# A change to a kernel

A Trainium2 kernel in raw Bass. Each change is traced through the code before it is run; then its result is given, and at the end why.

## The inputs

From the reference program:

~~~python
kernel_name = 'mk_conv_seq_d4_conv_nhwc512_r4_7338f1'
~~~

The reference program's inputs, by name, type and shape:

~~~text
x: float32 [8, 32, 32, 128]
L0_conv_gn_scale: float32 [128]
L0_conv_gn_bias: float32 [128]
L0_conv_w_qkv: float32 [128, 384]
L0_conv_w_out: float32 [128, 128]
L0_conv_b_out: float32 [128]
L1_conv_t: float32 [8]
L1_conv_gn_scale: float32 [128]
L1_conv_gn_bias: float32 [128]
L1_conv_w_qkv: float32 [128, 384]
L1_conv_b_qkv: float32 [384]
L1_conv_w_out: float32 [128, 128]
L1_conv_b_out: float32 [128]
L2_conv_ln_g: float32 [128]
L2_conv_ln_b: float32 [128]
L2_conv_Wq: float32 [128, 128]
L2_conv_bq: float32 [128]
L2_conv_Wk: float32 [128, 128]
L2_conv_bk: float32 [128]
L2_conv_Wv: float32 [128, 128]
L2_conv_bv: float32 [128]
L2_conv_Wp: float32 [128, 128]
L2_conv_bp: float32 [128]
L3_conv_gamma: float32 [128]
L3_conv_beta: float32 [128]
L3_conv_wq: float32 [128, 128]
L3_conv_bq: float32 [128]
L3_conv_wk: float32 [128, 128]
L3_conv_bk: float32 [128]
L3_conv_wv: float32 [128, 128]
L3_conv_bv: float32 [128]
L3_conv_wp: float32 [128, 128]
L3_conv_bp: float32 [128]
~~~

## The kernel

This version passes the check below. Parts that the changes do not touch are left out, as marked.

~~~python
from contextlib import ExitStack
import numpy as np
import concourse.bass as bass
from concourse import mybir
P = 128
IMAGES, TOKENS, CHANNELS = 8, 1024, 128
HEADS, HD = 8, 16
GROUP = 4
KT = TOKENS // P
HALF = TOKENS // 2
QT = KT // 2
LAYERS_WITH_HEADS = 2
HEAD_STAGES = [(0, 0), (0, 1)] + [s for i in range(IMAGES - 2) for s in ((1, i), (0, i + 2))] + [(1, 6), (1, 7)]
# ... lines 14 to 17 left out
ROUNDS = ROUNDS_OF_STAGE * len(HEAD_STAGES)
SLOTS = KT * ROUNDS
TILES = GROUP * KT
PROB_RING = 3
WORK_BANKS = 3
SUMS = 8
# ... lines 24 to 28 left out
PARTS = 2
PARTS_RING = 3
STACK = HD * len(Q_PART)
SHIFT = 2
# ... lines 33 to 38 stand in the diff
AX_X = mybir.AxisListType.X
# ... lines 40 to 46 stand in the diff
COLUMNS = HALVES + SMALL
NORM = ("stats", "", "gn1", "", "gn2", "", "apply")
NORM_FAST = ("stats", "gn1", "gn2", "apply")
def half_of(name):
    return int(name[-1]) if name[-1] in "01" else 0
def kind_of(name):
    return name if name in ("gn1", "gn2") else name.rstrip("01")
class Plan:
    FIRST_TILES = 40
    def __init__(self):
        self.beats, self.head_beat, self.full_beat = [], {}, {}
        n = 0
        for g in range(len(HEAD_STAGES)):
# ... lines 60 to 62 left out
            for _ in range(KT * FULLS_AFTER.get(g, 0)):
# ... lines 64 to 68 left out
        self.head_index = {s: g for g, s in enumerate(HEAD_STAGES)}
# ... lines 70 to 73 left out
        self.narrow = {c for b, (kind, _) in enumerate(self.beats)
                       if kind == "full" or len(self.tiles.get(b, [])) < 4 for c in self.extra.get(b, []) if c[0] == "chunk" and c[1] in HALVES}
        self.order = self.first()
        for b in range(len(self.beats)):
# ... lines 78 to 84 stand in the diff
                item[0] == "chunk" and item[1] not in NO_BANK + SMALL and item not in self.narrow)
# ... lines 86 to 106 stand in the diff
        return self.head_beat[g, 0] + slot
    def f(self, k, t):
        return self.full_beat[KT * k] + t
    def chain(self, beat, layer, image, names):
        for n in names:
            for m in n.split("+") if n else ():
                self.put(beat, ("chunk", m, layer, image))
            beat += 1
        return beat
    def project(self, beat, layer, image, names):
        end = self.chain(beat, layer, image, names)
        if layer < LAYERS_WITH_HEADS:
            g = self.head_index[layer, image]
            at = {}
            for n in names:
                for m in n.split("+") if n else ():
                    at[m] = beat
                beat += 1
            for c, n in enumerate(SPLIT):
                self.put(at[n] + 1, ("write", g, c))
                for piece in {"k1": ("k0",), "q0": ("q0",), "q1": ("k1", "q1")}.get(n, ()):
                    self.put(at[n] + 4, ("read", g, piece))
            self.available[g] = at["q1"]
        return end
    def place_chunks(self):
        h, f, put = self.h, self.f, self.put
        one = list(PROJECTIONS)
        two = ["k0+k1+q0+q1", "v0+v1"]
        ln = ["up", "lnstats0", "lnstats1", "lnapply0", "lnapply1", "back"]
        ln_fast = ["up", "lnstats0+lnstats1", "lnapply0+lnapply1", "back"]
        last = IMAGES - 1
        for i in range(IMAGES):
            g0, g1 = self.head_index[0, i], self.head_index[1, i]
# ... lines 140 to 142 left out
            if i >= 2:
                at = h(g0 - 2, {2: 24, 3: 23, 4: 18}.get(i, 14))
                put(at - (12 if i == 2 else 5), ("load", i))
                at = self.chain(at, 0, i, ["in", "stats", "", "gn1", "", "gn2", ""])
# ... lines 147 to 171 left out
            up = ["up", *NORM]
# ... lines 173 to 179 left out
    def place_tiles(self):
        ready = [0] * len(HEAD_STAGES)
# ... lines 182 to 189 left out
        time, most, least = [0.0], [self.FIRST_TILES], [self.FIRST_TILES]
        for b, (kind, _) in enumerate(self.beats):
# ... lines 192 to 202 left out
        done, at = [float(self.FIRST_TILES)], 0
        while at < ends:
            low, high, low_at, high_at, to = -1.0, 1e9, at, at, at
            while to < ends and low <= high:
                to += 1
                span = time[to] - time[at]
                if (least[to] - done[at]) / span >= low:
                    if (least[to] - done[at]) / span > high:
                        to, slope = high_at, high
                        break
                    low, low_at = (least[to] - done[at]) / span, to
                if (most[to] - done[at]) / span <= high:
                    if (most[to] - done[at]) / span < low:
                        to, slope = low_at, low
                        break
                    high, high_at = (most[to] - done[at]) / span, to
            else:
                to, slope = low_at, low
# ... lines 221 to 223 left out
        at = {b: tiles[counts[b]:counts[b + 1]] for b in range(ends)}
# ... lines 225 to 229 left out
    def first(self):
        order = [("load", 0), ("constants",), ("load", 1), ("merge",)]
# ... lines 232 to 259 left out
    def beat(self, b):
        kind, n = self.beats[b]
        groups, extra = self.tiles_of(b), list(self.extra.get(b, []))
        kinds = [self.beats[a][0] if 0 <= a < len(self.beats) else None for a in range(b - 2, b + 3)]
        def take(count):
            taken = sum(groups[:count], [])
            del groups[:count]
            return taken
        if kind == "head":
            r, s = n // KT, n % KT
            first, second = kinds[1] == "full", kinds[0] == "full" and kinds[1] == "head"
            own = not first and not second
            pairs = [("pair", 2 * n), ("pair", 2 * n + 1)] if own else []
            values, ends = [], []
            if first:
                ends.append(("y", self.beats[b - 1][1] // 2))
            elif n > 0:
                values = [("values", n - 1, 0, 1), ("values", n - 1, 1, 1)]
# ... lines 278 to 282 left out
            chunk = any(c[0] == "chunk" and c[1] not in NO_BANK for c in extra)
# ... lines 284 to 293 left out
            for step in steps:
# ... lines 295 to 298 left out
                elif step == "V":
                    order += shifts
                    order += ([("values", n - 1, 0, 2)] if len(values) == 2 else values) + ends
                elif step == "U":
                    order += values[:1]
                    values = values[1:]
                elif step == "C":
                    order += extra
            order += sum(groups, [])
            if kinds[3] == "full":
                m = self.beats[b + 1][1]
                order += [("scores", m), ("values", n, 0, 2), ("outputs", r), ("scores", m + 1)]
                groups = self.tiles_of(b + 1)
                order += take(len(groups) - 2) + [("back", r)] + take(2)
# ... lines 313 to 316 left out
        order = [("turn", n)]
        if n % 2 and kinds[0] == "full":
            order.append(("y", m - 1))
        if not self.tiles.get(b):
# ... lines 321 to 341 left out
    def count(self):
        self.bank, self.before, held, n = {}, {}, {}, 0
        self.use, self.takes, self.chunks = {}, {}, []
        self.gn, self.ln, self.roots, self.tile_nth = {}, {}, {}, {}
        self.norms_before = {}
# ... lines 347 to 355 stand in the diff
        for c, follows in reversed(list(zip(on_tensor, on_tensor[1:]))):
            if (c[0] == "shift" or c[0] == "chunk" and c[1] in COLUMNS) and (
                    follows[0] == "values" or follows in self.by_columns):
                self.by_columns.add(c)
        for item in self.order:
# ... lines 361 to 364 left out
            if kind == "pair":
                self.rows_first[item] = 1 - rows
            if self.in_work(item):
                bank = n % WORK_BANKS
                n += 1
                self.bank[item], self.before[item] = bank, held.get(bank)
                held[bank] = item
            elif self.in_pairs(item):
                self.half[item] = ring % 2
                ring += 1
                self.pairs_before[item] = pairs_held.get(self.half[item])
                pairs_held[self.half[item]] = item
# ... lines 377 to 386 stand in the diff
                self.ln[item[2:]] = len(self.ln)
                self.norms_before[item[2:]] = len(self.gn)
            if kind == "chunk" and item[1] in ("gn2", "lnstats1"):
                self.roots[item[2:]] = len(self.roots)
        phase = []
        first = {}
        for b, (kind, n) in enumerate(self.beats):
            if kind == "head":
                phase.append(n)
                if b + 1 == len(self.beats) or self.beats[b + 1][0] == "full":
                    for u in phase:
                        first[u] = phase[0]
                    phase = []
        self.prob = {u: (u - first[u] + 2) % PROB_RING for u in first}
        for b, (kind, n) in enumerate(self.beats):
            if kind == "head":
                at = self.prob[n]
                self.probs_before["exp", n] = probs_held.get(at)
                probs_held[at] = ("values", n)
            else:
                if n % 2 == 0:
                    at = 2 - n // 2 % 2
                    self.probs_before["turn", n // 2] = probs_held.get(at)
                    probs_held[at] = ("pv", n // 2)
                if self.beats[b - 1][0] == "head":
                    start, before = n, probs_held.get(0)
                self.probs_before["f_exp", n] = before if n - start < 2 else ("turned", n - 2)
                probs_held[0] = ("turned", n)
        for item in self.order:
            if item[0] == "values" and item[1] % KT == 0 and item[2] == 0:
                self.outs_before["values", item[1] // KT], outs_held = outs_held, ("outputs", item[1] // KT)
            if item[0] == "pv" and item[2] == 0:
                self.outs_before["pv", item[1]], outs_held = outs_held, ("y", item[1])
        for item in self.order:
# ... lines 421 to 423 left out
            elif item[0] == "chunk" and item[1] == "lnapply0":
                use = ("ln", item[3])
            elif item[0] == "chunk" and item[1] == "up" and item[2] == 3:
                use = ("up", item[3])
            if use:
                self.tmp_before[use], tmp_held = tmp_held, use
    def taker(self, item):
        return "act" if item[0] == "chunk" and kind_of(item[1]) in TAKEN_BY_ACT else "dve"
def attention_blocks(nc, x, weights, vectors, averages, out):
    plan = Plan()
    with ExitStack() as ctx:
        def sb(name, shape, dt=F32):
            return ctx.enter_context(nc.sbuf_tensor(name, shape, dt))
        def psum(name, shape, dt=F32):
            return ctx.enter_context(nc.psum_tensor(name, shape, dt))
        def sem(name):
            return ctx.enter_context(nc.semaphore(name))
# ... lines 441 to 448 left out
        x0 = sb("x0", [P, 2, TOKENS])
        h1 = sb("h1", [P, 2, TOKENS])
        h = sb("h", [P, TOKENS])
        x2tok = sb("x2tok", [P, KT, CHANNELS])
        y2 = sb("y2", [P, 2, KT, CHANNELS])
        q_full = sb("q_full", [P, 2, PARTS, TOKENS], F32R)
# ... lines 455 to 462 stand in the diff
        o_inv = sb("o_inv", [P, HALF // 32])
        o_both = sb("o_both", [P, 2, HALF // 32, 32])
        oT = sb("oT", [P, HALF])
# ... lines 466 to 480 left out
        qs = q_stack[:, :].rearrange("p (i a h t) -> p i a h t", i=2, a=2, h=HEAD_PAIRS)
        ks = k_stack[:, :].rearrange("p (i h a t) -> p i a h t", i=2, a=2, h=HEAD_PAIRS)
# ... lines 483 to 492 left out
        def w_out(layer, g=0):
# ... lines 494 to 497 left out
        pairs = psum("pairs", [P, 2, 2, HALF])
        outs = psum("outs", [P, HALF])
        work = psum("work", [P, WORK_BANKS, HALF])
        k_scratch = nc.dram_tensor("k_scratch", [PARTS, HD, HEADS, 2, HALF], F32, kind="Internal").ap()
        q_scratch = nc.dram_tensor("q_scratch", [PARTS, HD, 2, HEADS, HALF], F32, kind="Internal").ap()
# ... lines 503 to 507 left out
        ones_ready = sem("ones_ready")
        zeros_ready = sem("zeros_ready")
# ... lines 510 to 518 left out
        taken_by = {n: sem(f"taken_by_{n}") for n in ("act", "dve")}
        gn_step = sem("gn_step")
        ln_step = sem("ln_step")
        rstd_ready = sem("rstd_ready")
# ... lines 523 to 528 stand in the diff
        tile_full = sem("tile_full")
        tile_max = sem("tile_max")
        max_ready = sem("max_ready")
        shift_hi = sem("shift_hi")
# ... lines 533 to 549 left out
        def taken(*chunk):
            item = chunk if chunk[0] == "shift" else ("chunk", *chunk)
            return taken_by[plan.taker(item)], plan.takes[item] + 1
        def bank_of(item):
            if item in plan.bank:
                return work[:, plan.bank[item], :]
            both = pairs[:, plan.half[item], :, :]
            return both[:, 0, :] if item[0] == "chunk" and item[1][-1] in "01" else both.rearrange("p a k -> p (a k)")
# ... lines 558 to 568 left out
            return y2[:, 1, :, :] if i == 1 else tmp[:, :, :]
        def image_at(tensor, i):
            return tensor[i].rearrange("(p j) c -> p j c", j=KT)
        def full_stage(n):
# ... lines 573 to 585 stand in the diff
            before = plan.tmp_before[use]
            if before is None:
                return None
            if before[0] == "load":
                return taken("in", 0, before[1])
# ... lines 591 to 596 stand in the diff
                def load(i):
                    if i >= 2:
# ... lines 599 to 606 stand in the diff
                    for part in range(PARTS):
                        to = k_scratch[part, :, :, half, :] if n == "k" else q_scratch[part, :, half, :, :]
                        to = to.rearrange("r h t -> h r t")
                        sp.dma_start(to, parts[:, at, part, :].bitcast(F32)).then_inc(parts_out[at], 16)
                def read(g, piece):
# ... lines 612 to 623 stand in the diff
                        for first, count in ((both, PARTS * HD), (again, HD)):
                            part = slice(ROWS * half + first, ROWS * half + first + count)
                            if n == "k":
                                rows = ks[part, g % 2, :, some, :].rearrange("r a m t -> r m (a t)")
                                heads = k_scratch.rearrange("b r (m h) a t -> h (b r) m (a t)", h=2)
                                heads = heads[half, 0:count, some, :]
                            else:
                                rows = qs[part, g % 2, at, :, :]
                                heads = q_scratch.rearrange("b r a (m h) t -> h a (b r) m t", h=2)[half, at, 0:count]
                            sp.dma_start(rows.bitcast(F32), heads).then_inc(stacked[piece], 16)
                def shift(r):
                    first, a, i = heads_of(r)
                    sp.wait_ge(*taken("shift", r))
                    for half in range(2):
                        for j in range(SHIFT):
                            at = ROWS * (half + 1) - SHIFT + j
                            row = qs[at:at + 1, i, a, first:first + GROUP // 2, :]
                            part = shift_parts[TILES // 4 * half:TILES // 4 * (half + 1), j, :]
                            sp.dma_start(row.rearrange("o h (n q) -> o (h n) q", n=QT).bitcast(F32),
                                         part.bitcast(F32)).then_inc(shift_in[r % 2], 16)
                def store(m):
# ... lines 645 to 649 left out
                    sp.wait_ge(f_y, m + 1)
                    sp.dma_start(image_at(out, i)[:, tiles, :], y2[:, i % 2, tiles, :]
                                 ).then_inc(y_stored[i % 2], 16)
                for item in plan.order:
# ... lines 654 to 656 left out
                    elif kind == "constants":
                        sp.dma_start(avg[:, :], averages).then_inc(averages_loaded, 16)
                        sp.dma_start(vec[:, :], vectors).then_inc(vectors_loaded, 16)
                        sp.dma_start(w[:, :], weights).then_inc(weights_loaded, 16)
                    elif kind == "merge":
                        sp.wait_ge(weights_loaded, 16)
                        columns = slice(12 * P, 16 * P)
                        for n in range(GROUP):
                            rows = slice(2 * HD * n, 2 * HD * n + HD)
                            to = w[2 * HD * n + HD:2 * HD * (n + 1), columns].rearrange("r (l g c) -> r l g c", l=2, g=2)
                            both = weights[rows, columns].rearrange("r (l g c) -> r l g c", l=2, g=2)
                            sp.dma_start(to[:, :, 0, :], both[:, :, 1, :]).then_inc(weights_merged, 16)
                    elif kind == "write":
                        write(*item[1:])
# ... lines 671 to 676 left out
                sp.wait_ge(y_stored[0], 16 * 2 * IMAGES // 2)
                sp.wait_ge(y_stored[1], 16 * (2 * (IMAGES // 2 - 1) + QT))
            @block.gpsimd
            def _(pool):
                def inverse_root(layer, i):
# ... lines 682 to 684 left out
                    else:
                        pool.wait_ge(*taken("gn2", layer, i))
                    nc.gpsimd.tensor_tensor(rstd[:, 0:n], var_eps[:, 0:n], minus_half[:, 0:n],
                                            ALU.pow).then_inc(rstd_ready, 1)
                def deviation(layer, i):
                    step0 = GN_STEPS * plan.gn[layer, i]
                    pool.wait_ge(*taken("gn1", layer, i))
                    nc.gpsimd.tensor_tensor(dev[:, :], mv[:, 0, 0:1], gmean[:, :], ALU.subtract
                                            ).then_inc(gn_step, 1)
                    pool.wait_ge(gn_step, step0 + 4)
                    nc.gpsimd.tensor_tensor(dev[:, :], dev[:, :], dev[:, :], ALU.mult).then_inc(gn_step, 1)
                    pool.wait_ge(gn_step, step0 + 5)
                    nc.gpsimd.tensor_tensor(var_in[:, :], dev[:, :], mv[:, 0, 1:2], ALU.add).then_inc(gn_step, 1)
                def scale_and_shift(layer, i):
                    step0 = GN_STEPS * plan.gn[layer, i]
# ... lines 700 to 702 left out
                    nc.gpsimd.tensor_tensor(gscale[:, :], rstd[:, 0:1], vec_of(layer, 0), ALU.mult
                                            ).then_inc(gn_step, 1)
                    pool.wait_ge(gn_step, step0 + 7)
                    nc.gpsimd.tensor_tensor(gshift[:, 0:1], gmean[:, :], gscale[:, :], ALU.mult
                                            ).then_inc(gn_step, 1)
                    pool.wait_ge(gn_step, step0 + 8)
                    nc.gpsimd.tensor_tensor(gshift[:, 1:2], vec_of(layer, 1), gshift[:, 0:1], ALU.subtract
                                            ).then_inc(gn_step, 1)
# ... lines 711 to 718 left out
                def add_bias(layer, i):
                    if layer == 2:
                        pool.wait_ge(ln_step, LN_STEPS * (plan.ln[layer, i] + 1))
                        to = x2tok[:, :, :]
                    else:
                        pool.wait_ge(*taken("up", 3, i))
                        to = y2[:, i % 2, :, :]
                    if plan.full_index[layer, i] == 0:
# ... lines 727 to 736 stand in the diff
                    if kind == "outputs":
                        scale_outputs(item[1])
                    if kind != "chunk":
                        continue
                    name, layer, i = item[1:]
                    if name == "gn1":
                        deviation(layer, i)
                    elif name in ("gn2", "lnstats1"):
# ... lines 745 to 757 stand in the diff
            def _(act):
                def chunk(item):
                    _, name, layer, i = item
                    kind, half = kind_of(name), half_of(name)
                    if kind == "apply":
# ... lines 763 to 769 stand in the diff
                    act.wait_ge(bank_full, plan.use[item] + 1)
                    if kind == "in":
                        last = nc.scalar.copy(x0[:, i % 2, :], bank)
                    elif kind == "up" and layer == 2:
# ... lines 774 to 776 left out
                    elif kind == "up":
                        if tmp_free(("up", i)):
                            act.wait_ge(*tmp_free(("up", i)))
                        last = nc.scalar.copy(tmp_columns, bank)
                    elif kind == "back":
                        last = nc.scalar.activation(h[:, :], bank, ACT.Identity,
                                                    bias=vec_of(layer, 1), scale=vec_of(layer, 0))
                    elif kind == "v" and layer < LAYERS_WITH_HEADS:
                        to = v_heads[:, plan.head_index[layer, i] % 2, tiles_of(half), 0:HEADS * (HD + 1)]
                        to = to.rearrange("p j (h d) -> p j h d", h=HEADS)[:, :, :, 0:HD]
                        last = nc.scalar.copy(to, by_token.rearrange("p j (h d) -> p j h d", h=HEADS))
# ... lines 788 to 802 stand in the diff
                    if r > 0:
                        act.wait_ge(shift_in[(r - 1) % 2], 16 * SHIFTS * ((r + 1) // 2))
                    nc.scalar.copy(shift_parts[:, 0, :], bank_of(("shift", r))[0:TILES // 2, 0:P]
                                   ).then_inc(shift_hi, 1)
                def probs_free(use):
                    before = plan.probs_before[use]
                    if before is None:
                        return
                    kind, n = before
                    if kind == "values":
# ... lines 813 to 817 left out
                def exp(t):
# ... lines 819 to 822 left out
                    nc.scalar.activation(probs[:, plan.prob[u], 2 * n:2 * n + 2, :],
                                         pairs[:, plan.half["pair", t], :, :], ACT.Exp,
                                         scale=HEAD_SCALE).then_inc(exp_done, 1)
                def full_exp(n):
                    act.wait_ge(f_max, n + 1)
                    probs_free(("f_exp", n))
                    nc.scalar.activation(p_full[:, n % 2, :], bank_of(("scores", n)), ACT.Exp,
                                         bias=neg_max1[:, n % SUMS:n % SUMS + 1],
                                         accum_out=sum1[:, n % SUMS:n % SUMS + 1]).then_inc(f_exp, 1)
                def full_copy(n):
# ... lines 833 to 836 left out
                    nc.scalar.copy(pT_full[m % 2][:, :, P * (n % 2):P * (n % 2 + 1)],
                                   bank_of(("turn", n)).rearrange("p (k q) -> p k q", q=P)).then_inc(f_copied, 1)
                act.wait_ge(exponents_ready, 1)
                nc.scalar.copy(neg_max1[:, :], minus_half[:, :])
                for item in plan.order:
                    kind = item[0]
                    if kind == "chunk":
                        chunk(item)
                    elif kind == "shift":
                        shift(item[1])
# ... lines 847 to 853 left out
            def _(dve):
                def chunk(item):
                    _, name, layer, i = item
                    kind, half = kind_of(name), half_of(name)
                    if (layer, i) in plan.gn:
                        step0 = GN_STEPS * plan.gn[layer, i]
                    if (layer, i) in plan.ln:
                        ln_step0 = LN_STEPS * plan.ln[layer, i]
                    if kind == "stats":
                        dve.wait_ge(*taken({0: "in", 1: "out1", 3: "up"}[layer], 0 if layer == 1 else layer, i))
                        if step0 > 0:
                            dve.wait_ge(gn_step, step0)
                        for t in range(2):
                            nc.vector.bn_stats(stats[:, t, :], normed_of(layer, i)[:, columns_of(t)]
                                               ).then_inc(gn_step, 1)
                        dve.wait_ge(gn_step, step0 + 2)
                        nc.vector.bn_aggr(mv[:, 0, :], stats[:, 0:2, :]).then_inc(gn_step, 1)
                    elif kind == "gn1":
                        dve.wait_ge(bank_full, plan.use[item] + 1)
                        nc.vector.tensor_copy(gmean[:, :], bank_of(item)[:, 0:1]).then_inc(taken_by["dve"], 1)
                    elif kind == "gn2":
# ... lines 875 to 880 stand in the diff
                            dve.wait_ge(gn_step, GN_STEPS * (plan.norms_before[layer, i] - 1) + 6)
                        for j in range(QT * half, QT * (half + 1)):
                            last = nc.vector.bn_stats(stats[:, j, :], x2tok[:, j, :])
                        last.then_inc(ln_step, 1)
# ... lines 885 to 889 left out
                        nc.vector.tensor_scalar(var_eps[:, tiles_of(half)], mv[:, tiles_of(half), 1],
                                                LN_EPS, None, ALU.add).then_inc(ln_step, 1)
                    elif kind == "lnapply":
# ... lines 893 to 896 left out
                        for j in range(QT * half, QT * (half + 1)):
                            last = nc.vector.tensor_scalar(tmp[:, j, :], x2tok[:, j, :], mv[:, j, 0:1],
                                                           rstd[:, j:j + 1], ALU.subtract, ALU.mult)
                        last.then_inc(ln_step, 1)
                    elif kind == "out":
                        x_of = x0 if layer == 0 else h1
                        dve.wait_ge(bank_full, plan.use[item] + 1)
                        if (layer, i, half) == (0, 0, 0):
                            dve.wait_ge(biases_ready, 1)
# ... lines 906 to 917 stand in the diff
                                            shift_parts[:, 0, :].bitcast(F32), ALU.subtract
                                            ).then_inc(taken_by["dve"], 1)
                def tile_maximum(r, n):
# ... lines 921 to 923 left out
                    nc.vector.tensor_reduce(part_max[:, r % 2, column:column + 1], bank_of(("tile", r, n)),
# ... lines 925 to 938 left out
                def turn_back(r):
                    dve.wait_ge(o_scaled, r + 1)
                    if r > ROUNDS_OF_STAGE:
                        last_out = ("out1", *HEAD_STAGES[r // ROUNDS_OF_STAGE - 1])
                        if r % 2:
                            last_out = ("out0", *HEAD_STAGES[r // ROUNDS_OF_STAGE])
                        dve.wait_ge(bank_full, plan.use["chunk", *last_out] + 1)
                    elif r % 2:
                        dve.wait_ge(bank_full, plan.use["chunk", "out0", *HEAD_STAGES[0]] + 1)
                    nc.vector.transpose(oT[:, :],
                                        o_both[:, r % 2, :, :].rearrange("p b c -> p (b c)")).then_inc(o_ready, 1)
                def full_max(n):
                    dve.wait_ge(f_scores, n + 1)
                    nc.vector.tensor_reduce(neg_max1[:, n % SUMS:n % SUMS + 1],
                                            bank_of(("scores", n)), AX_X, ALU.max, negate=True).then_inc(f_max, 1)
# ... lines 954 to 957 left out
                def full_output(m):
# ... lines 959 to 965 left out
                    for j in range(2):
                        n = 2 * m + j
                        t = n % KT
                        skip = x2tok[:, t, :] if layer == 2 else y2[:, i % 2, t, :]
                        last = nc.vector.scalar_tensor_tensor(
                            y2[:, i % 2, t, :], outs[:, P * j:P * (j + 1)],
# ... lines 972 to 978 stand in the diff
                    nc.vector.tensor_scalar(qbias[:, layer:layer + 1], vec_of(layer, 2), scale, None, ALU.mult
                                            ).then_inc(qbias_ready, 1)
                for item in plan.order:
                    kind = item[0]
                    if kind == "chunk":
                        chunk(item)
                    elif kind == "biases":
# ... lines 986 to 997 left out
                        nc.vector.tensor_tensor(obias[:, 1:2], outs[:, 0:1], vec_of(1, 4), ALU.add)
# ... lines 999 to 1001 left out
                        nc.vector.tensor_copy(turned_weights[:, 1, :], outs[:, 0:P])
                        nc.vector.tensor_copy(w_of(2, 2), outs[:, P:2 * P]).then_inc(products_kept, 1)
                        dve.wait_ge(products_ready, 1)
# ... lines 1005 to 1012 stand in the diff
                        turn_outputs(item[1])
                    elif kind == "back":
                        turn_back(item[1])
# ... lines 1016 to 1022 left out
            def _(pe):
                def wait_for_bank(item):
                    before = plan.before[item]
                    if before is None:
                        return
                    if before[0] == "tile":
                        pe.wait_ge(tile_max, plan.tile_nth[before] + 1)
                    elif before[0] == "shift":
                        pe.wait_ge(*taken(*before))
                    else:
                        pe.wait_ge(*taken(*before[1:]))
                def turn(bank, blocks, source):
                    for n, j in enumerate(blocks):
                        last = nc.tensor.transpose(bank[:, P * n:P * (n + 1)], source(j), ident)
                    return last
                def product(item, to, weights, moving):
                    if item not in plan.by_columns:
                        return nc.tensor.matmul(to, weights, moving, start=True, stop=True)
                    for n in range(P // 32):
                        some = slice(32 * n, 32 * (n + 1))
                        last = nc.tensor.matmul(to[some, :], weights[:, some], moving, start=True, stop=True)
                    return last
                def chunk(item):
                    _, name, layer, i = item
                    if name in NO_BANK:
                        return
                    kind, half = kind_of(name), half_of(name)
                    bank = bank_of(item)
                    if item in plan.bank:
# ... lines 1052 to 1054 left out
                    if kind == "in":
                        pe.wait_ge(image_loaded[i % 2], 16 * (i // 2 + 1))
                        last = turn(bank, range(KT), lambda j: loaded_image(i)[:, j, :])
                    elif kind == "up" and layer == 2:
                        pe.wait_ge(*taken("out1", 1, i))
                        last = turn(bank, range(KT), lambda j: h1[:, i % 2, P * j:P * (j + 1)])
# ... lines 1061 to 1066 left out
                    elif kind == "gn1":
                        pe.wait_ge(gn_step, GN_STEPS * plan.gn[layer, i] + 3)
                        last = product(item, bank[:, 0:1], group_avg[layer], mv[:, 0, 0:1])
                    elif kind == "gn2":
                        pe.wait_ge(gn_step, GN_STEPS * plan.gn[layer, i] + 6)
                        last = product(item, bank[:, 0:1], group_avg[layer], var_in[:, :])
                    elif kind in ("q", "k", "v"):
                        if layer == 2:
                            pe.wait_ge(*taken("back", 2, i))
# ... lines 1076 to 1091 left out
                    elif kind == "out":
                        pe.wait_ge(weights_merged, 16 * GROUP)
                        pe.wait_ge(o_ready, 2 * plan.head_index[layer, i] + half + 1)
                        last = product(item, bank, w_out(layer), oT[:, :])
                    last.then_inc(bank_full, 1)
                def shift(r):
                    wait_for_bank(("shift", r))
                    pe.wait_ge(max_ready, r + 1)
                    to = bank_of(("shift", r))[0:TILES // 2, 0:P]
# ... lines 1101 to 1105 left out
                def score_tile(r, n):
                    first, a, i = heads_of(r)
# ... lines 1108 to 1115 left out
                def wait_for_pairs(item):
                    before = plan.pairs_before[item]
                    if before is None:
                        return
                    if before[0] == "pair":
                        pe.wait_ge(exp_done, before[1] + 1)
                    elif before[0] == "scores":
                        pe.wait_ge(f_exp, before[1] + 1)
                    elif before[0] == "turn":
                        pe.wait_ge(f_copied, before[1] + 1)
                    else:
                        pe.wait_ge(*taken(*before[1:]))
                def pair(t):
                    u, n = t // 2, t % 2
                    r, key = u // KT, u % KT
                    first, a, i = heads_of(r)
# ... lines 1132 to 1134 left out
                    start = plan.rows_first["pair", t]
                    for half in (start, 1 - start):
                        rows = slice(ROWS * half, ROWS * (half + 1))
                        last = nc.tensor.matmul(pairs[:, plan.half["pair", t], half, :],
                                                ks[rows, i, key // QT, first + n, P * (key % QT):P * (key % QT + 1)],
                                                qs[rows, i, a, first + n, :], start=True, stop=True)
                    last.then_inc(pair_full, 1)
                def wait_for_outs(before):
                    if before is None:
                        return
                    if before[0] == "outputs":
                        pe.wait_ge(o_turned, before[1] + 1)
                    else:
                        pe.wait_ge(f_y, before[1] + 1)
                def values(u, start, count):
                    r, key = u // KT, u % KT
                    first, a, i = heads_of(r)
                    columns = slice(HALF // 2 * start, HALF // 2 * (start + count))
                    pe.wait_ge(exp_done, 2 * (u + 1))
                    if key == 0 and start == 0:
                        before = plan.outs_before["values", r]
                        if r == 0:
                            pe.wait_ge(products_kept, 2)
                        wait_for_outs(before)
                    for n in range(GROUP):
                        at = (HD + 1) * (2 * first + n)
# ... lines 1161 to 1163 left out
                                                start=key == 0 and start == 0,
                                                stop=key == KT - 1 and start + count == 2)
                    if start + count == 2:
                        last.then_inc(pv_done, 1)
# ... lines 1168 to 1175 stand in the diff
                    for q, key in products:
                        for half in range(2):
                            last = nc.tensor.matmul(pairs[:, plan.half["scores", n], half, :],
                                                    q_full[:, k % 2, q, queries], k_full[:, k % 2, key, columns_of(half)],
                                                    start=(q, key) == products[0], stop=(q, key) == products[-1])
                    last.then_inc(f_scores, 1)
                def full_turn(n):
                    pe.wait_ge(f_exp, n + 1)
                    wait_for_pairs(("turn", n))
                    turn(bank_of(("turn", n)), range(KT), lambda j: p_full[:, n % 2, P * j:P * (j + 1)]
                         ).then_inc(f_turned, 1)
                def full_values(m, step):
                    at, layer, i = full_stage(2 * m)
                    j = step // QT
                    if step == 0:
                        pe.wait_ge(*taken("v1", layer, i))
# ... lines 1192 to 1199 left out
                def biases():
# ... lines 1201 to 1205 left out
                    for n in range(2):
                        to = outs[:, P * (n + 1):P * (n + 2)]
                        nc.tensor.matmul(to, bias_columns[:, n, :], w_out(2 + n), start=True, stop=False)
                        nc.tensor.matmul(to, bias_columns[:, 2 + n, :], ident, start=False, stop=True)
# ... lines 1210 to 1218 left out
                for item in plan.order:
                    kind = item[0]
                    if kind == "chunk":
                        chunk(item)
# ... lines 1223 to 1281 left out
~~~

## The check

Each version is built for the chip and then run in the instruction-level simulator with its race detector on. The run must end, and the outputs must be finite and agree with the reference within bounds. A version can fail by a data race, a semaphore race, a deadlock, NaN or inf, wrong values, a read of memory that it has not written, or a refusal by the build. The simulator fills memory that was never written with NaN and refuses most reads of bytes that still belong to an earlier tile.

## Change 1, to the kernel above

~~~diff
--- before.py
+++ after.py
@@ -33,6 +33,7 @@
 SHIFTS = 2 * SHIFT
 ROWS = P // 2
 HEAD_PAIRS = HEADS // 2
+STACK_COLUMNS = 2 * HEAD_PAIRS * TOKENS
 F32, F32R = mybir.dt.float32, mybir.dt.float32r
 ALU = mybir.AluOpType
 ACT = mybir.ActivationFunctionType
@@ -40,7 +41,7 @@
 GN_STEPS, LN_STEPS = 9, 8
 NO_BANK = ("stats", "apply", "lnstats0", "lnstats1", "lnapply0", "lnapply1")
 SMALL = ("gn1", "gn2")
-TAKEN_BY_ACT = ("in", "up", "back", "v")
+TAKEN_BY_ACT = ("in", "up", "back", "v", "k", "q")
 PROJECTIONS = ("k0", "k1", "q0", "q1", "v0", "v1")
 SPLIT = ("k0", "k1", "q0", "q1")
 HALVES = PROJECTIONS + ("out0", "out1")
@@ -78,7 +79,6 @@
             self.order += self.beat(b)
         m = self.full_tiles // 2 - 1
         self.order += self.full_values(2 * m + 1) + [("y", m)]
-        self.place_remainders()
         self.count()
     def in_pairs(self, item):
         return (item[0] in ("pair", "scores", "turn") or
@@ -86,21 +86,6 @@
     def in_work(self, item):
         return (item[0] in ("tile", "shift") or item[0] == "chunk" and item[1] not in NO_BANK and
                 not self.in_pairs(item))
-    def place_remainders(self):
-        for n in reversed(range(len(self.order))):
-            item = self.order[n]
-            if item[0] != "chunk" or item[1] not in SPLIT:
-                continue
-            at, pairs, works = n + 1, 0, 0
-            while at < len(self.order) and self.order[at][0] not in ("tile", "write", "values", "rest"):
-                pairs += self.in_pairs(self.order[at])
-                works += self.in_work(self.order[at])
-                if pairs == 2 or works == WORK_BANKS:
-                    break
-                at += 1
-            else:
-                at += at < len(self.order) and self.order[at][0] == "tile"
-            self.order.insert(at, ("rest", *item[1:]))
     def put(self, beat, *items):
         self.extra.setdefault(beat, []).extend(items)
     def h(self, g, slot):
@@ -347,9 +332,11 @@
         self.pairs_before, pairs_held = {}, {}
         self.probs_before, probs_held = {}, {}
         self.outs_before, outs_held = {}, None
+        self.slot_before, slots_held = {}, {}
+        self.parts_sent, sent = {}, [0] * PARTS_RING
         self.tmp_before, tmp_held = {}, None
         ring = 0
-        self.half, self.rows_first, self.upper = {}, {}, {}
+        self.half, self.rows_first, self.split = {}, {}, {}
         on_tensor = [c for c in self.order if c[0] in ("tile", "pair", "values", "shift", "scores", "turn", "pv") or
                      c[0] == "chunk" and c[1] not in NO_BANK]
         self.by_columns = set()
@@ -377,10 +364,14 @@
             if kind == "shift" or kind == "chunk" and item[1] not in NO_BANK:
                 self.use[item] = len(self.use)
             if kind == "chunk" and item[1] in SPLIT:
-                self.upper[item[1:]] = len(self.upper)
-            elif kind in ("shift", "rest") or kind == "chunk" and item[1] not in NO_BANK:
-                taken = ("chunk", *item[1:]) if kind == "rest" else item
-                self.takes[taken] = sum(self.taker(c) == self.taker(item) for c in self.takes)
+                slot = len(self.split) % PARTS_RING
+                self.slot_before[item[1:]], slots_held[slot] = slots_held.get(slot), item[1:]
+                self.split[item[1:]] = len(self.split)
+                if item[2] < LAYERS_WITH_HEADS:
+                    sent[slot] += 1
+                    self.parts_sent[item[1:]] = sent[slot]
+            if kind == "shift" or kind == "chunk" and item[1] not in NO_BANK:
+                self.takes[item] = sum(self.taker(c) == self.taker(item) for c in self.takes)
             if kind == "chunk" and item[1] == "stats":
                 self.gn[item[2:]] = len(self.gn)
             if kind == "chunk" and item[1] == "lnstats0":
@@ -455,8 +446,8 @@
         k_full = sb("k_full", [P, 2, PARTS, TOKENS], F32R)
         v_full = sb("v_full", [P, 2, KT, CHANNELS])
         parts = sb("parts", [P, PARTS_RING, PARTS, HALF], F32R)
-        q_stack = sb("q_stack", [P, 2 * HEAD_PAIRS * TOKENS], F32R)
-        k_stack = sb("k_stack", [P, 2 * HEAD_PAIRS * TOKENS], F32R)
+        q_stack = sb("q_stack", [P, STACK_COLUMNS], F32R)
+        k_stack = sb("k_stack", [P, STACK_COLUMNS], F32R)
         v_heads = sb("v_heads", [P, 2, KT, HEADS * (HD + 1) + HD - 1])
         probs = sb("probs", [P, PROB_RING, GROUP, HALF])
         o_turn = sb("o_turn", [P, HALF // 32, 32])
@@ -523,6 +514,7 @@
         h_ready = sem("h_ready")
         skip_ready = sem("skip_ready")
         upper_ready = sem("upper_ready")
+        lower_ready = sem("lower_ready")
         scaled_ready = sem("scaled_ready")
         parts_out = [sem(f"parts{n}_out") for n in range(PARTS_RING)]
         stacked = {n: sem(f"{n}_stacked") for n in SPLIT}
@@ -573,13 +565,15 @@
             return (n // KT, *FULL_STAGES[n // KT])
         def parts_of(name, layer, i):
             if layer < LAYERS_WITH_HEADS:
-                both = parts[:, (4 * plan.head_index[layer, i] + SPLIT.index(name)) % PARTS_RING, :, :]
+                both = parts[:, slot_of(name, layer, i), :, :]
             else:
                 to = q_full if name[0] == "q" else k_full
                 both = to[:, plan.full_index[layer, i] % 2, :, columns_of(half_of(name))]
             return both[:, 0, :], both[:, 1, :]
         def bias_of(name, layer):
             return qbias[:, layer:layer + 1] if name[0] == "q" else vec_of(layer, 3)
+        def split_done(name, layer, i):
+            return lower_ready, plan.split[name, layer, i] + 1
         def y_done(layer, i, pairs_of_tiles):
             return f_y, QT * plan.full_index[layer, i] + pairs_of_tiles
         def tmp_free(use):
@@ -591,6 +585,17 @@
             if before[0] == "ln":
                 return taken("back", 2, before[1])
             return h_ready, plan.gn[3, before[1]] + 1
+        def slot_of(name, layer, i):
+            return plan.split[name, layer, i] % PARTS_RING
+        def raw_of(name, layer, i):
+            return parts[:, slot_of(name, layer, i), 1, :].bitcast(F32)
+        def slot_free(name, layer, i):
+            before = plan.slot_before[name, layer, i]
+            if before is None:
+                return None
+            if before[1] < LAYERS_WITH_HEADS:
+                return parts_out[slot_of(name, layer, i)], 16 * PARTS * plan.parts_sent[before]
+            return split_done(*before)
         with nc.Block() as block:
             @block.sync
             def _(sp):
@@ -599,8 +604,8 @@
                         sp.wait_ge(*tmp_free(("load", i)))
                     sp.dma_start(loaded_image(i), image_at(x, i)).then_inc(image_loaded[i % 2], 16)
                 def write(g, c):
-                    n, half, at = SPLIT[c][0], half_of(SPLIT[c]), (4 * g + c) % PARTS_RING
-                    sp.wait_ge(*taken(SPLIT[c], *HEAD_STAGES[g]))
+                    n, half, at = SPLIT[c][0], half_of(SPLIT[c]), slot_of(SPLIT[c], *HEAD_STAGES[g])
+                    sp.wait_ge(*split_done(SPLIT[c], *HEAD_STAGES[g]))
                     if g > 0:
                         sp.wait_ge(stacked[n + "0"], 64 * g)
                         sp.wait_ge(stacked[n + "1"], 64 * g)
@@ -612,12 +617,13 @@
                     n, at = piece[0], half_of(piece)
                     first = 0 if n == "k" else 2
                     if g == 0:
-                        sp.wait_ge(ones_ready if n == "k" else zeros_ready, 2)
+                        sp.wait_ge(*((ones_ready, 2) if n == "k" else (zeros_ready, 3)))
                     if g >= 2:
                         sp.wait_ge(pair_full, 2 * STAGE_SLOTS * (g - 1))
-                    for c in range(4 * g + first, 4 * g + first + 2):
+                    for c in range(first, first + 2):
                         if n == "k" or c % 2 == at:
-                            sp.wait_ge(parts_out[c % PARTS_RING], 16 * PARTS * (c // PARTS_RING + 1))
+                            part = (SPLIT[c], *HEAD_STAGES[g])
+                            sp.wait_ge(parts_out[slot_of(*part)], 16 * PARTS * plan.parts_sent[part])
                     some = slice(HEAD_PAIRS // 2 * at, HEAD_PAIRS // 2 * (at + 1))
                     both, again = (0, PARTS * HD) if n == "k" else (HD, 0)
                     for half in range(2):
@@ -727,10 +733,15 @@
                         pool.wait_ge(biases_ready, 1)
                     bias = obias_row[:, layer - 2, :].unsqueeze(1).to_broadcast([P, KT, CHANNELS])
                     nc.gpsimd.tensor_tensor(to, to, bias, ALU.add).then_inc(skip_ready, 1)
-                def fill(half, stack, value, ready):
-                    first = ROWS * half + ROWS // 2
-                    nc.gpsimd.memset(stack[first:first + ROWS // 2, :].bitcast(F32), value).then_inc(ready, 1)
-                fill(0, k_stack, 1.0, ones_ready)
+                def split(name, layer, i):
+                    n = plan.split[name, layer, i]
+                    upper, lower = parts_of(name, layer, i)
+                    pool.wait_ge(*taken(name, layer, i))
+                    nc.gpsimd.tensor_copy(upper, raw_of(name, layer, i)).then_inc(upper_ready, 1)
+                    pool.wait_ge(upper_ready, n + 1)
+                    nc.gpsimd.tensor_tensor(lower, raw_of(name, layer, i), upper.bitcast(F32), ALU.subtract
+                                            ).then_inc(lower_ready, 1)
+                nc.gpsimd.memset(k_stack[ROWS // 2:ROWS, :].bitcast(F32), 1.0).then_inc(ones_ready, 1)
                 pool.wait_ge(ones_ready, 1)
                 for item in plan.order:
                     kind = item[0]
@@ -745,13 +756,8 @@
                         inverse_root(layer, i)
                         if name == "gn2":
                             scale_and_shift(layer, i)
-                        if (name, layer, i) == ("gn2", 0, 0):
-                            pool.wait_ge(gn_step, GN_STEPS)
-                            fill(1, k_stack, 1.0, ones_ready)
-                            pool.wait_ge(ones_ready, 2)
-                            pool.wait_ge(zeros_ready, 1)
-                            fill(1, q_stack, 0.0, zeros_ready)
-                            pool.wait_ge(zeros_ready, 2)
+                    elif name in SPLIT:
+                        split(name, layer, i)
                     elif name == "lnapply1" or name == "up" and layer == 3:
                         add_bias(layer, i)
             @block.scalar
@@ -763,7 +769,7 @@
                         act.wait_ge(gn_step, GN_STEPS * (plan.gn[layer, i] + 1))
                         nc.scalar.activation(h_of(layer, i), normed_of(layer, i), ACT.Identity,
                                              bias=gshift[:, 1:2], scale=gscale[:, :]).then_inc(h_ready, 1)
-                    if kind not in TAKEN_BY_ACT and name not in SPLIT:
+                    if kind not in TAKEN_BY_ACT:
                         return
                     bank = bank_of(item)
                     by_token = bank.rearrange("p (j c) -> p j c", c=CHANNELS)
@@ -788,15 +794,12 @@
                     elif kind == "v":
                         last = nc.scalar.copy(v_full[:, plan.full_index[layer, i] % 2, tiles_of(half), :], by_token)
                     else:
-                        if layer < LAYERS_WITH_HEADS:
-                            n = 4 * plan.head_index[layer, i] + SPLIT.index(name)
-                            if n >= PARTS_RING:
-                                act.wait_ge(parts_out[n % PARTS_RING], 16 * PARTS * (n // PARTS_RING))
+                        if slot_free(name, layer, i):
+                            act.wait_ge(*slot_free(name, layer, i))
                         if (name, layer, i) == ("q0", 0, 0):
                             act.wait_ge(qbias_ready, 4)
-                        nc.scalar.activation(parts_of(name, layer, i)[0], bank, ACT.Identity,
-                                             bias=bias_of(name, layer)).then_inc(upper_ready, 1)
-                        return
+                        last = nc.scalar.activation(raw_of(name, layer, i), bank, ACT.Identity,
+                                                    bias=bias_of(name, layer))
                     last.then_inc(taken_by["act"], 1)
                 def shift(r):
                     act.wait_ge(bank_full, plan.use["shift", r] + 1)
@@ -875,6 +878,8 @@
                         dve.wait_ge(bank_full, plan.use[item] + 1)
                         nc.vector.tensor_scalar(var_eps[:, 0:1], bank_of(item)[:, 0:1], GN_EPS, None, ALU.add
                                                 ).then_inc(taken_by["dve"], 1)
+                        if (layer, i) == (0, 0):
+                            fill_stacks()
                     elif kind == "lnstats":
                         if half == 0:
                             dve.wait_ge(*taken("up", layer, i))
@@ -906,12 +911,11 @@
                         nc.vector.scalar_tensor_tensor(x_of[:, i % 2, columns_of(half)], bank_of(item),
                                                        obias[:, layer:layer + 1], x_of[:, i % 2, columns_of(half)],
                                                        ALU.add, ALU.add).then_inc(taken_by["dve"], 1)
-                def rest(name, layer, i):
-                    upper, to = parts_of(name, layer, i)
-                    dve.wait_ge(upper_ready, plan.upper[name, layer, i] + 1)
-                    nc.vector.scalar_tensor_tensor(to, bank_of(("chunk", name, layer, i)), bias_of(name, layer),
-                                                   upper.bitcast(F32), ALU.add, ALU.subtract
-                                                   ).then_inc(taken_by["dve"], 1)
+                def fill_stacks():
+                    nc.vector.memset(q_stack[ROWS // 2:ROWS, STACK_COLUMNS // 2:].bitcast(F32), 0.0
+                                     ).then_inc(zeros_ready, 1)
+                    nc.vector.memset(k_stack[ROWS + ROWS // 2:P, :].bitcast(F32), 1.0).then_inc(ones_ready, 1)
+                    nc.vector.memset(q_stack[ROWS + ROWS // 2:P, :].bitcast(F32), 0.0).then_inc(zeros_ready, 1)
                 def shift(r):
                     dve.wait_ge(shift_hi, r + 1)
                     nc.vector.tensor_tensor(shift_parts[:, 1, :], bank_of(("shift", r))[0:TILES // 2, 0:P],
@@ -972,7 +976,8 @@
                             inv1[:, n % SUMS:n % SUMS + 1], skip, ALU.mult, ALU.add)
                     last.then_inc(f_y, 1)
                 nc.vector.memset(minus_half[:, :], -0.5).then_inc(exponents_ready, 1)
-                nc.vector.memset(q_stack[ROWS // 2:ROWS, :].bitcast(F32), 0.0).then_inc(zeros_ready, 1)
+                nc.vector.memset(q_stack[ROWS // 2:ROWS, 0:STACK_COLUMNS // 2].bitcast(F32), 0.0
+                                 ).then_inc(zeros_ready, 1)
                 dve.wait_ge(vectors_loaded, 16)
                 for layer in range(4):
                     scale = 1.0 if layer < LAYERS_WITH_HEADS else FULL_SCALE
@@ -1005,8 +1010,6 @@
                         nc.vector.tensor_copy(w_of(3, 2), outs[:, 2 * P:3 * P]).then_inc(products_kept, 1)
                     elif kind == "tile":
                         tile_maximum(*item[1:])
-                    elif kind == "rest":
-                        rest(*item[1:])
                     elif kind == "shift":
                         shift(item[1])
                     elif kind == "outputs":
@@ -1168,8 +1171,8 @@
                 def full_scores(n):
                     k, layer, i = full_stage(n)
                     if n % KT == 0:
-                        pe.wait_ge(*taken("k1", layer, i))
-                        pe.wait_ge(*taken("q1", layer, i))
+                        pe.wait_ge(*split_done("k1", layer, i))
+                        pe.wait_ge(*split_done("q1", layer, i))
                     wait_for_pairs(("scores", n))
                     queries = slice(P * (n % KT), P * (n % KT + 1))
                     products = list(zip(Q_PART, K_PART))
~~~

### Trace

1. The diff, hunk by hunk.
   - `STACK_COLUMNS` = 2·4·1024 = 8192, the old stack width.
   - `TAKEN_BY_ACT` gains k and q.
   - `place_remainders` and every "rest" item go.
   - `count` gains `slot_before`, `parts_sent` and `split`, and SPLIT chunks enter `takes` at their own place.
   - Semaphore `lower_ready` is added, with helpers `split_done`, `slot_of`, `raw_of` and `slot_free`.
   - SP `write` and `read` use the new slots and waits.
   - Pool gains `split` and loses its `fill` calls.
   - ACT writes one raw fp32 result to `parts[:, slot, 1, :]`.
   - DVE loses `rest` and gains `fill_stacks`.
   - PE `full_scores` waits on `split_done`.

2. Do the `taken_by` counts agree with the increments? `takes[item]` counts earlier items of the same taker in plan order. `kind_of("k0")` is "k", so `taker` gives act. ACT walks the same order and now reaches `last.then_inc(taken_by["act"], 1)` for in, up, back, v, k and q, once each. DVE no longer increments for SPLIT, and `takes` no longer counts those as dve. For order in, k0, k1 the waits are 1, 2, 3, matching.

3. PSUM release. The bank of a split chunk has one reader now, ACT. `wait_for_bank` and `wait_for_pairs` go through `taken(*before[1:])`, which resolves to the act semaphore after that read. With "rest" gone there is no second reader to protect, and the bank sequence is unaffected because `in_work` never counted "rest".

4. Slots by hand. `split` numbers 0, 1, 2, 3 are k0, k1, q0, q1 of the first head stage, giving slots 0, 1, 2, 0. Sent counts are 1, 1, 1, 2. ACT at q1 has `slot_before` = k0 and waits `parts_out[0]` ≥ 16·2·1 = 32, two full DMAs. The next head k0 (if number 4) uses slot 1 and waits 32 there. Can increments of a later write fill an earlier count? The later write to a slot needs its split, which needs ACT's raw write, which waited for the full earlier count, so no. The DMA rule in the Trainium skill's "DMA: Bandwidth & Descriptors", that only the full count proves landing, is kept.

5. A middle trip with a full stage. Suppose head chunk A, full chunk B, head chunk C hold one slot in turn. B's ACT write waits for A's DMAs. C's ACT write waits `split_done(*before)`, the Pool subtraction that read B's raw. C's Pool write of part 0 follows C's `taken`, hence also A's DMAs. `parts_sent` is only raised when `item[2] < LAYERS_WITH_HEADS`, so B adds nothing, and SP writes nothing for it. SP's `read` finds the slot through `slot_of(*part)` with part = (name, layer, image), the same key form as `item[1:]`. For q0 c=2, for q1 c=3, for k both 0 and 1. Agreed.

6. Pool `split`: wait taken, copy to `upper`, wait `upper_ready` n+1, subtract into `lower`. `upper_ready` has Pool as its only incrementer now, once per SPLIT chunk in plan order, so n+1 names exactly this copy. In head layers `lower` and raw are the same bytes at the same positions, an elementwise in-place operation with equal addresses. The copy reads raw before the subtraction overwrites it, and the wait on `upper_ready` orders them. Both operands are SBUF, so Pool is legal; the PSUM read stays on ACT. Shapes are [128, 512] on each side. The output dtype F32R carries the rounding as it did on ACT; the Trainium skill does not say how Pool rounds it, a residual doubt.

7. `q_full` and `k_full` are now written by Pool. Do reads of stage k−2 finish first? Pool waits `taken`, ACT waited `bank_full` of the projection, and PE issued that matmul after the old reads in its own stream. "TensorE: Matmul & The Clock Gate" says matmuls start and complete in program order. PE's new reads wait `split_done` for k1 and q1; `lower_ready` is raised by Pool alone, and each later split waits on its own copy behind the earlier subtraction, so k0 and q0 are covered. That ordering does not rest on DVE.

8. Stack fills. Rows 32..63 of k by Pool at the start; rows 96..127 of k by DVE; q rows 32..63 columns 0..4095 at the start, 4096..8191 in `fill_stacks`, then rows 96..127. Coverage equals the old one. Increments: ones 1+1 = 2, zeros 1+2 = 3, matching `(ones_ready, 2)` and `(zeros_ready, 3)`. Start partitions 32 and 96 with 32 rows are quadrant blocks.

9. `ones_ready` now has two engines incrementing. Can DVE's increment satisfy `pool.wait_ge(ones_ready, 1)`? DVE reaches `fill_stacks` after `bank_full` of gn2 (0,0). PE issues gn2 only at `gn_step` 6, and Pool produces steps 4 to 6 in `deviation`, after that wait in its own stream. The DVE increment is therefore always later, and the pair is not a semaphore race.

10. DMA writes overlap the filled rows: k's second piece covers rows 32..47 and q's first covers 16..47, likewise at 64 offset. Each first-stage `read` waits for the fills, and g=1 follows on SP. Shift rows 62, 63, 126, 127 are written after `stacked` has led to tiles and shift, behind SP's zeros wait. The removed Pool waits (`gn_step` 9, ones 2, zeros 1 and 2) served only those fills; the next norm's Pool work waits for `taken("gn1")`, behind DVE's `gn_step` wait.

11. Can the new ACT wait deadlock? For "k0+k1+q0+q1" in one beat, q1 waits Pool's split of k0. Pool follows the plan order, and k0's raw is already out, so Pool's remaining work before it is earlier work. When the earlier holder is a head chunk, ACT waits for an SP write placed one beat later (`at[n] + 1`). That write needs `split_done` and `stacked` ≥ 64g, reads of the previous stage, whose pairs gate lies two stages further back. A cycle needs an SP item between them that depends on ACT work past the wait. The placement of full chunks and stores is in left-out lines, so this cannot be closed completely, but reads come at +4 and writes at +1, which leaves the write ahead of its own stage's reads.

12. Biases and names. `qbias_ready` 4 is still awaited at q0 (0,0), and `vec_of(layer, 3)` is read by ACT as before. `plan.upper` is replaced by `plan.split` in printed uses. `fill_stacks` is defined before the order loop calls `chunk`. No SBUF is added, and one semaphore is.

13. Weighing. No certain fault appears. The riskiest new access is ACT's raw write into a slot shared by head and full chunks; `act.wait_ge(*slot_free(name, layer, i))` closes it. The remaining risks are a cycle ACT to SP in the unseen placement and Pool's F32R rounding. The forecast is that this version should pass.

Verdict before the run: it passes the check (chance of passing: 82 in 100).

### Result

The version passed the check. It also gave the right result on a Trainium2 chip.

## Why change 1 passed

A near version failed with a data race:

~~~text
RaceCondition: Serialization hazard (Pool instruction with Q7 core 0 writing SBUF partitions 32-47 then Pool instruction with Q7 core 2 writing SBUF partitions 32-47): the earlier instruction is Pool instruction #5 and engine Pool is only synchronized with Pool instructions through #4 when the current instruction issues; two Q7 cores both reading, or both writing, the same 16 SBUF partitions at the same time can corrupt data and hang the Pool engine (seen on trn2 hardware). Make the Pool engine wait for the earlier instruction's completion before it issues the current one.
Earlier instruction:
[cut]
~~~

From that version to this one:

~~~diff
--- before.py
+++ after.py
@@ -334,5 +334,5 @@
         self.outs_before, outs_held = {}, None
         self.slot_before, slots_held = {}, {}
-        self.slot_writes, writes = {}, [0] * PARTS_RING
+        self.parts_sent, sent = {}, [0] * PARTS_RING
         self.tmp_before, tmp_held = {}, None
         ring = 0
@@ -369,6 +369,6 @@
                 self.split[item[1:]] = len(self.split)
                 if item[2] < LAYERS_WITH_HEADS:
-                    writes[slot] += 1
-                    self.slot_writes[item[1:]] = writes[slot]
+                    sent[slot] += 1
+                    self.parts_sent[item[1:]] = sent[slot]
             if kind == "shift" or kind == "chunk" and item[1] not in NO_BANK:
                 self.takes[item] = sum(self.taker(c) == self.taker(item) for c in self.takes)
@@ -595,5 +595,5 @@
                 return None
             if before[1] < LAYERS_WITH_HEADS:
-                return parts_out[slot_of(name, layer, i)], 16 * PARTS * plan.slot_writes[before]
+                return parts_out[slot_of(name, layer, i)], 16 * PARTS * plan.parts_sent[before]
             return split_done(*before)
         with nc.Block() as block:
@@ -624,5 +624,5 @@
                         if n == "k" or c % 2 == at:
                             part = (SPLIT[c], *HEAD_STAGES[g])
-                            sp.wait_ge(parts_out[slot_of(*part)], 16 * PARTS * plan.slot_writes[part])
+                            sp.wait_ge(parts_out[slot_of(*part)], 16 * PARTS * plan.parts_sent[part])
                     some = slice(HEAD_PAIRS // 2 * at, HEAD_PAIRS // 2 * (at + 1))
                     both, again = (0, PARTS * HD) if n == "k" else (HD, 0)
@@ -743,4 +743,5 @@
                                             ).then_inc(lower_ready, 1)
                 nc.gpsimd.memset(k_stack[ROWS // 2:ROWS, :].bitcast(F32), 1.0).then_inc(ones_ready, 1)
+                pool.wait_ge(ones_ready, 1)
                 for item in plan.order:
                     kind = item[0]
~~~

The easiest place to break is the Pool stream's first write. `nc.gpsimd.memset(k_stack[ROWS // 2:ROWS, :].bitcast(F32), 1.0)` starts at partition 32, so, counted from that start, core 0 writes partitions 32-47. Pool instructions over all 128 partitions from partition 0, such as the `dev` subtraction in `deviation`, give 32-47 to core 2. The GPSIMD page says consecutive Pool instructions are no barrier between cores, so core 2 can begin while core 0 is still filling. The message supplies the deciding rule: two cores both writing the same 16 partitions can corrupt data and hang the engine, even where the tensors differ.

`pool.wait_ge(ones_ready, 1)` after the memset holds the stream until the fill completes. DVE's own `ones_ready` increment cannot meet it: that comes after gn2's bank, which needs Pool's later `gn_step` increments.

The near version lacks only this wait; its other differences rename `slot_writes` to `parts_sent`. Its message names core 0 then core 2 on 32-47. The pair is likely the memset and the first full-height write, since the message text is cut.

The passing kernel had the same wait after `fill(0, k_stack, 1.0, ones_ready)`. Its Pool fill at partition 96 had waits around it; here that fill is on DVE. The printed per-image Pool operands all start at 0, so their core maps agree.

The trace in hindsight. No single step decided it: the slot, split and stack-fill counts in steps 2 to 10 were recounted and hold. The real risk was missed. Step 9 examines `pool.wait_ge(ones_ready, 1)` only as a possible semaphore race and never asks what it orders; step 8 notes the starts at 32 and 96 but not the Q7 core map; step 13 puts the risk in `slot_free`.

Step 11 rested on placement lines left out, and step 7 on PE order that those lines set. The pass settles the simulator's side of the ACT to SP cycle and of Pool's F32R rounding; the separate right result on the chip supports both there for that run.

To carry over. When a Pool fill starting above partition 0 is rewritten or its neighbours change, count the Q7 cores from each operand's start and check that a wait on the fill's completion or an explicit drain stands before the next Pool instruction in which another core writes those 16 partitions, even if the tensors differ.
